# A change to a kernel

A Trainium2 kernel in raw Bass. Each change is traced through the code before it is run; then its result is given, and at the end why.

## The inputs

From the reference program:

~~~python
kernel_name = 'mk_prb_d1_jaxref_r4_58ec1c'
~~~

The reference program's inputs, by name, type and shape:

~~~text
L0_attn_inputs_q: float32 [16, 512, 256]
L0_attn_Wq: float32 [256, 256]
L0_attn_bq: float32 [256]
L0_attn_Wk: float32 [256, 256]
L0_attn_bk: float32 [256]
L0_attn_Wv: float32 [256, 256]
L0_attn_bv: float32 [256]
L0_attn_Wo: float32 [256, 256]
L0_attn_bo: float32 [256]
L0_ffn_w_in: float32 [1024, 256]
L0_ffn_w_out: float32 [256, 512]
L0_ffn_w1: float32 [1024, 256]
L0_ffn_w2: float32 [8, 256, 512]
L0_ffn_wg: float32 [2, 256]
L0_ffn_we: float32 [8, 256]
L0_ffn_gb: float32 [2]
L0_ffn_eb: float32 [8]
~~~

## The kernel

This version passes the check below. Parts that the changes do not touch are left out, as marked.

~~~python
import numpy as np
import concourse.bass as bass
from concourse import mybir
from contextlib import ExitStack
def layer_program(nc, x, w_k, w_v, w_q, w_o, w_in, w_out, w_exp, w_rt, b_q, b_kl, b_vo,
                  c_stay, c_round, out):
    f32, f32r, bf16, i32 = mybir.dt.float32, mybir.dt.float32r, mybir.dt.bfloat16, mybir.dt.int32
    ALU = mybir.AluOpType
    ACT = mybir.ActivationFunctionType
    AX = mybir.AxisListType.X
    P = 128
    B, S, D = 16, 512, 256
    N = B * S
    TB = S // P
    DC = D // P
    HC = 4
    E = 8
    NCLS = 12
    PAIRS = [(j, i) for j in range(4) for i in range(j + 1, 4)]
    NSLOT = 32
    TILES = (N + NCLS * (P - 1)) // P
    NH = (TILES + TB - 1) // TB
    NT = NH * TB
    GT = 2 * TB
    NG = (TILES + GT - 1) // GT
    LAST_TILES = TILES - (NG - 1) * GT
    CAP = N + P
    SENT = NCLS * CAP
    ROWS = SENT + P
    H1 = 512
    W1 = 2 * 1024
    UNIT = E * HC * D // B
    KS = 7
    EPS_LN, EPS_N = 1e-5, 1e-6
    h_d = nc.dram_tensor("h_d", (ROWS, H1), f32, kind="Internal").ap()
    tab_d = nc.dram_tensor("tab_d", (ROWS, 4), i32, kind="Internal").ap()
    ctx = ExitStack()
    with ctx:
        def sb(name, shape, dt):
            return ctx.enter_context(nc.sbuf_tensor(name, shape, dt))
        def sem(name):
            return ctx.enter_context(nc.semaphore(name))
        def pair(name, shape):
            return sb(name + "_hi", shape, f32r), sb(name + "_lo", shape, f32r)
        KL = D + 10
# ... lines 46 to 52 left out
        xt = sb("xt", [P, TB, D], f32)
        res = sb("res", [P, TB, D], f32)
        xn = xt
        xnT_hi, xnT_lo = pair("xnT", [P, DC, S])
# ... lines 57 to 59 left out
        phik = sb("phik", [P, TB, D], f32)
# ... lines 61 to 67 left out
        NROW = 16 + 4 * NSLOT
        stay = sb("stay", [P, 2 * P + DC * 32 + NROW + 11], f32)
        ident = stay[:, 0:P]
# ... lines 71 to 128 left out
        idx_cur = sb("idx_cur", [P, 2, TB], i32)
        hs = [phik[:, 0:2, :].rearrange("p t d -> p (t d)"), phik[:, 2:4, :].rearrange("p t d -> p (t d)"),
              expt[:, 0, :], expt[:, 1, :]]
        hb = [xt[:, 0:2, :].rearrange("p t d -> p (t d)"), xt[:, 2:4, :].rearrange("p t d -> p (t d)"),
              kb[:, 0:2, :].rearrange("p t d -> p (t d)"), kb[:, 2:4, :].rearrange("p t d -> p (t d)")]
        hT = [phiq[:, n, :].rearrange("p (j k) -> p j k", j=HC) for n in range(2)]
        rh_hi = [xnT_hi[:, n, :].rearrange("p (j k) -> p j k", j=HC) for n in range(2)] + [h_hi[:, n, :].rearrange("p (j k) -> p j k", j=HC) for n in range(2)]
# ... lines 136 to 148 left out
        bank = [ctx.enter_context(nc.psum_tensor(f"bank{i}", [P, 512], f32)) for i in range(8)]
# ... lines 150 to 169 left out
        t_done = sem("t_done")
# ... lines 171 to 173 left out
        hid_done = sem("hid_done")
        rh_done = sem("rh_done")
# ... lines 176 to 180 left out
        y_done = sem("y_done")
        info_done = sem("info_done")
        thi = sem("thi")
# ... lines 184 to 192 left out
        mhi_rdy = sem("mhi_rdy")
        kvT_rdy = sem("kvT_rdy")
        xn_rdy = sem("xn_rdy")
        tlo = sem("tlo")
        kb_rdy = sem("kb_rdy")
        phik_rdy = sem("phik_rdy")
        phiq_rdy = sem("phiq_rdy")
# ... lines 200 to 208 left out
        qn_rdy = sem("qn_rdy")
        qlo_rdy = sem("qlo_rdy")
        mlo_rdy = sem("mlo_rdy")
        base_rdy = sem("base_rdy")
# ... lines 213 to 221 left out
        res_rdy = sem("res_rdy")
        hlo_rdy = sem("hlo_rdy")
        row_st = sem("row_st")
        hs_st = sem("hs_st")
# ... lines 226 to 237 left out
        def wait(e, s, n):
            if not isinstance(n, int) or n > 0:
                e.wait_ge(s, n)
        def wait_apart(e, s, n):
            wait(e, s, n)
            if not isinstance(n, int):
                e.sem_inc(passed, 1)
        def rows_of(engine, first, n):
            return nc.values_load_multi_w_load_instructions(at_i[:, bass.ds(first, n)], [engine], min_val=0, max_val=SENT,
                                                            skip_runtime_bounds_check_because="tile_list sums one slot or none for each tile")[1]
        def first_row(b):
            return isinstance(b, int) and b == 0
        def rounds(e, body, n):
            body(0, False)
            with e.Fori(1, n - 1) as i:
                body(i, False)
            body(n - 1, True)
        def flat(buf):
            return buf[:, :, :].rearrange("p t n -> p (t n)")
        def by_chunk(cols, n):
            return cols.rearrange("p (c n) -> p c n", n=n)
# ... lines 259 to 272 left out
        def out_rows(b):
            return out[bass.ds(b * S, S), :].rearrange("(t p) d -> p t d", p=P)
        def x_rows(b):
            return x[bass.ds(b, 1), :, :].rearrange("o (t p) d -> p (o t) d", p=P)
        def mm3(e, to, w_hi, w_lo, m_hi_, m_lo_, first_, last_, free=False):
            e.matmul(to, w_hi, m_hi_, start=first_, stop=False, skip_group_check=free)
            e.matmul(to, w_hi, m_lo_, start=False, stop=False, skip_group_check=free)
            return e.matmul(to, w_lo, m_hi_, start=False, stop=last_, skip_group_check=free)
        def pieces(e, at, t, first):
            for i in range(first, first + 2):
                e.dma_start(hb[t][32 * i:32 * i + 32, :].rearrange("p (b f) -> p b f", b=TB),
                            h_d[bass.ds(at, P), i * P:(i + 1) * P].rearrange("(b p) f -> p b f", b=TB)).then_inc(h_ld[t], 16)
        @block.sync
        def _(sp):
            sp.dma_start(xt[:, :, :], x[0, :, :].rearrange("(t p) d -> p t d", p=P)).then_inc(x_ld, 16)
            def loads(done, pairs, stage):
                for to, of in [(buf, of) for buf, of, _, _ in stage] + pairs:
                    sp.dma_start(to, of).then_inc(done, 16)
# ... lines 291 to 298 left out
            sp.dma_start(tab_d[SENT:ROWS, :], fill[:, 0, :]).then_inc(fill_st, 16)
            def load(b, last):
                if not last:
                    sp.wait_ge(t_done, DC * (b + 1))
                    sp.dma_start(xt[:, :, :], x_rows(b + 1)).then_inc(x_ld, 16)
                if first_row(b):
                    sp.wait_ge(ffn_split, 1)
                else:
                    wait_apart(sp, base_rdy, DC * b)
                    sp.dma_start(out_rows(b - 1), res[:, :, :]).then_inc(base_st, 16)
                    wait_apart(sp, base_st, 16 * b)
                sp.dma_start(res[:, :, :], x_rows(b)).then_inc(r_ld, 16)
                if first_row(b):
                    sp.wait_ge(w1_split, 1)
                    loads(out_w_ld, [], stage_out)
                    sp.wait_ge(ffn_split, 3)
                else:
                    sp.wait_ge(wexp_split, b)
                sp.dma_start(wstage[:, 0:UNIT], w_exp[:, bass.ds(b * UNIT + W1, UNIT)]).then_inc(w_ld, 16)
            rounds(sp, load, B)
            sp.wait_ge(zero_set, 1)
            sp.wait_ge(ends_rdy, 1)
            for n in range(NCLS + 1):
# ... lines 322 to 332 left out
            sp.wait_ge(fill_st, 16 * (NCLS + 1))
            sp.wait_ge(row_st, 16 * TB * B)
            sp.wait_ge(hs_st, 16 * TB * B)
            sp.wait_ge(t_done, DC * B)
            def tiles_in(q):
                wait_apart(sp, tab_ld, 16 * TB * q)
                rows_at = rows_of(mybir.EngineType.SP, q * TB, TB)
                for t in range(TB):
                    at = rows_at[t]
                    if first_row(q) and t == 2:
                        sp.wait_ge(qlo_rdy, DC * B)
                    wait_apart(sp, tr_done, TB * q + t - 3)
                    pieces(sp, at, t, 0)
                    sp.dma_start(tab[:, bass.ds(q * TB + t, 1), :].rearrange("p t w -> p (t w)"),
                                 tab_d[bass.ds(at, P), :]).then_inc(tab_ld, 16)
            tiles_in(0)
            sp.wait_ge(base_rdy, DC * B)
            sp.dma_start(out_rows(B - 1), res[:, :, :]).then_inc(base_st, 16)
            with sp.Fori(1, NH) as q:
                tiles_in(q)
        @block.tensor
        def _(pe):
            def transposes(b):
                pe.wait_ge(xn_rdy, b + 1)
                for c in range(DC):
                    for t in range(TB):
                        mm = pe.transpose(bank[2 + 2 * c][:, t * P:(t + 1) * P], xn[:, t, c * P:(c + 1) * P], ident)
                    mm.then_inc(t_done, 1)
            w1_hi = wexp_hi[:, 0:W1].rearrange("p (c n) -> p c n", c=DC)
            w1_lo = wexp_lo[:, 0:W1].rearrange("p (c n) -> p c n", c=DC)
            def hidden(j, banks):
                for half in range(2):
                    lo = half * 512 + j * P
                    for c in range(DC):
                        mm = mm3(pe, bank[banks[half]][:, :], win_hi[:, c, lo:lo + P], win_lo[:, c, lo:lo + P],
                                 xnT_hi[:, c, :], xnT_lo[:, c, :], c == 0, c == DC - 1)
                mm.then_inc(hid_done, 1)
            def routed(t, banks):
                for half in range(2):
                    for c in range(DC):
                        mm = mm3(pe, bank[banks[half]][:, :], xnT_hi[:, c, t * P:(t + 1) * P], xnT_lo[:, c, t * P:(t + 1) * P],
                                 w1_hi[:, c, half * H1:(half + 1) * H1], w1_lo[:, c, half * H1:(half + 1) * H1], c == 0, c == DC - 1)
                mm.then_inc(rh_done, 1)
            def batch(b, last):
                for t in range(TB):
# ... lines 378 to 421 left out
                W = NSLOT
# ... lines 423 to 454 left out
                for c in range(DC):
                    mm = pe.matmul(bank[(6, 2)[c]][:, :], spread[:, c, :], qn_hi[:, 1, :], start=True, stop=True)
                    mm.then_inc(nb_done, 1)
                pe.wait_ge(rg_rdy, TB * b + 3)
                hidden(2, (3, 7))
                if last:
                    pe.wait_ge(info_rdy, 1)
                    pe.wait_ge(rank_rd, B)
                    for n in range(3):
                        mm = pe.matmul(bank[5][0:1, n * NT:(n + 1) * NT], info[0:NT, n:n + 1], ident[0:NT, 0:NT],
                                       start=True, stop=True)
                    mm.then_inc(info_done, 1)
                pe.wait_ge(rg_rdy, TB * (b + 1))
                hidden(3, (0, 1))
                pe.wait_ge(mlo_rdy, b + 1)
                pe.wait_ge(qn_rdy, DC * (b + 1))
                if not last:
                    transposes(b + 1)
                def y(t):
                    return bank[5 + t // 2][:, (t % 2) * D:(t % 2 + 1) * D]
                pe.wait_ge(rank_rd, b + 1)
# ... lines 476 to 479 left out
                for js in ((0, 1), (2,)):
                    pe.wait_ge(hlo_rdy, HC * b + js[-1] + 1)
                    for t in range(TB):
                        for j in js:
                            mm3(pe, y(t), h_hi[:, j, t * P:(t + 1) * P], h_lo[:, j, t * P:(t + 1) * P],
                                wout_hi[:, j, :], wout_lo[:, j, :], t % 2 == 0 and j == 0, False, True)
                pe.wait_ge(qlo_rdy, DC * (b + 1))
                pe.wait_ge(hlo_rdy, HC * (b + 1))
                for t in range(TB):
                    for c in range(DC):
# ... lines 490 to 493 left out
                    if t % 2 == 1:
                        mm.then_inc(y_done, 1)
            pe.wait_ge(kv_w_ld, 16 * 4)
            transposes(0)
            pe.wait_ge(w_split, 1)
            rounds(pe, batch, B)
            pe.wait_ge(wexp_split, B)
# ... lines 501 to 503 left out
            expert_regs = [nc.alloc_registers(f"expert{n}", [mybir.EngineType.PE]) for n in range(2 * GT)]
            def experts_in(q, half):
                nc.regs_load(expert_regs[2 * TB * half:2 * TB * (half + 1)],
                             experts_i[:, bass.ds(q * TB, TB), :].rearrange("p t n -> p (t n)"))
            def group(g, last):
                tiles = LAST_TILES if last else GT
                for t in range(tiles):
                    at = [nc.snap(r, [mybir.EngineType.PE], min_val=0, max_val=(E - 1) * HC * D)
                          for r in expert_regs[2 * t:2 * t + 2]]
                    wait(pe, ysum, GT * g + t - 7)
                    if first_row(g) and t in (5, 6):
                        pe.wait_ge(base_rdy, DC * B - 6 + t)
                    pe.wait_ge(tlo2, GT * g + t + 1)
                    for n in range(2):
# ... lines 518 to 522 left out
                        if n == 0 and t % TB == 0 and not last:
                            experts_in(2 * g + t // TB + 1, 1 - t // TB)
                    mm.then_inc(sw_done, 1)
            experts_in(0, 0)
            rounds(pe, group, NG)
        @block.scalar
        def _(act):
            def high_parts(stage):
                for buf, _, hi, _ in stage:
                    act.copy(hi, buf).then_inc(w_round, 1)
            def t_high(b):
                for c in range(DC):
                    act.wait_ge(t_done, DC * b + c + 1)
                    wait(act, hid_done, HC * b)
                    wait(act, rh_done, TB * b)
                    act.copy(xnT_hi[:, c, :], bank[2 + 2 * c][:, :]).then_inc(thi, 1)
            def silu(b, j, gate_bank):
                act.wait_ge(hid_done, HC * b + j + 1)
                wait(act, hlo_rdy, HC * b + j - 1)
                act.activation(gated[:, j % 2, :], bank[gate_bank][:, :], ACT.Silu).then_inc(sil_rdy, 1)
            def high(b, j):
                act.wait_ge(gate_rdy, HC * b + j + 1)
                act.copy(h_hi[:, j, :], gated[:, j % 2, :]).then_inc(hhi_rdy, 1)
            def routed_silu(b, t, gate_bank):
                act.wait_ge(rh_done, TB * b + t + 1)
                act.activation(hs[t], bank[gate_bank][:, :], ACT.Silu).then_inc(rsil_rdy, 1)
            def batch(b, last):
                if first_row(b):
                    act.wait_ge(w_split, 2)
                    act.wait_ge(const_set, 1)
                for i in range(2):
                    act.wait_ge(v_done, 2 * b + i + 1)
                    wait(act, acc_done, b)
                    act.copy(v[:, 2 * i:2 * i + 2, :, 0:P],
                             bank[7 if i == 0 else 0][:, :].rearrange("p (t c n) -> p t c n", t=2, c=DC)).then_inc(v_rdy, 1)
                    act.wait_ge(kb_rdy, TB * b + 2 * i + 2)
                    wait(act, hs_st, 16 * TB * b)
                    src = kb[:, 2 * i:2 * i + 2, :].rearrange("p t n -> p (t n)")
                    act.activation(expt[:, i, :], src, ACT.Relu, scale=-1.0).then_inc(neg_rdy, 1)
                    act.wait_ge(neg_rdy, 4 * b + i + 1)
                    act.activation(expt[:, i, :], expt[:, i, :], ACT.Exp, scale=-1.0).then_inc(ek_rdy, 1)
                act.wait_ge(lg_rdy, b + 1)
                act.activation(ex[:, :, :], lg[:, :, :], ACT.Exp).then_inc(ex_rdy, 1)
                for o in range(DC):
                    act.wait_ge(q_done, DC * b + o + 1)
                    act.wait_ge(phik_rdy, 2 * b + o + 1)
                    act.activation(expt[:, o, :], bank[4 + o][:, :], ACT.Relu, bias=nbq[:, o:o + 1], scale=-1.0).then_inc(neg_rdy, 1)
                    act.activation(relut[:, o, :], bank[4 + o][:, :], ACT.Relu, bias=bq[:, o:o + 1])
                    act.wait_ge(neg_rdy, 4 * b + o + 3)
                    act.activation(expt[:, o, :], expt[:, o, :], ACT.Exp, scale=-1.0).then_inc(eq_rdy, 1)
                wait(act, y_done, DC * b)
                if first_row(b):
                    act.wait_ge(w1_split, 2)
                silu(b, 0, 6)
                high(b, 0)
                silu(b, 1, 0)
                high(b, 1)
                act.wait_ge(acc_done, b + 1)
                act.wait_ge(phiq_rdy, DC * (b + 1))
                routed_silu(b, 0, 3)
                act.wait_ge(kvt_done, b + 1)
                act.copy(kvT[:, :, :].rearrange("p c n -> p (c n)"), bank[2][:, 0:DC * P]).then_inc(kvT_rdy, 1)
                routed_silu(b, 1, 0)
                routed_silu(b, 2, 3)
                act.wait_ge(m_done, b + 1)
                act.copy(m_hi[:, :, :].rearrange("p c n -> p (c n)"), bank[4][:, :]).then_inc(mhi_rdy, 1)
                routed_silu(b, 3, 0)
                for c in range(DC):
                    act.wait_ge(qn_rdy, DC * b + c + 1)
                    act.copy(qn_hi[:, c, :], qn[:, c, :]).then_inc(qhi_rdy, 1)
                silu(b, 2, 3)
                high(b, 2)
                silu(b, 3, 0)
                high(b, 3)
                if not last:
                    t_high(b + 1)
            act.wait_ge(kv_w_ld, 16 * 4)
            high_parts(stage_kv)
            act.wait_ge(q_w_ld, 16 * 4)
            high_parts(stage_q)
            t_high(0)
            act.wait_ge(in_w_ld, 16 * 2)
            high_parts(stage_in)
            act.wait_ge(w1_ld, 16 * 2)
            high_parts(stage_w1[:1])
            rounds(act, batch, B)
            def high_tile(t, g):
                act.wait_ge(tr_done, GT * g + t + 1)
                wait(act, sw_done, GT * g + t - 3)
                act.copy(rh_hi[t % TB], hT[t % 2]).then_inc(thi2, 1)
            def group(g, last):
                tiles = LAST_TILES if last else GT
                if not last:
                    rows_at = rows_of(mybir.EngineType.Activation, g * GT + TB, GT)
                for t in range(tiles):
                    if not first_row(g) or t > 0:
                        if first_row(g) and t == 2:
                            act.wait_ge(y_done, DC * B)
                        high_tile(t, g)
                    if not last:
                        pieces(act, rows_at[t], t % TB, 2)
            act.wait_ge(infoi_rdy, 1)
            act.wait_ge(zero_st, 16 * (NCLS + 1))
            act.wait_ge(hs_st, 16 * TB * B)
            act.wait_ge(t_done, DC * B)
            rows_at = rows_of(mybir.EngineType.Activation, 0, TB)
            for t in range(2):
                pieces(act, rows_at[t], t, 2)
            act.wait_ge(hid_done, HC * B)
            act.wait_ge(rh_done, TB * B)
            high_tile(0, 0)
            act.wait_ge(qlo_rdy, DC * B)
# ... lines 635 to 638 left out
        def _(dve):
            LN_LINKS, RT_LINKS = 2, 21
            PER = LN_LINKS + RT_LINKS
            state = [0, 0]
            def start(n):
                state[:] = n, 0
            def link(ins):
                ins.then_inc(v_link, 1)
                state[1] += 1
                dve.wait_ge(v_link, state[0] + state[1])
            def norm(b):
                dve.wait_ge(x_ld, 16 * (b + 1))
                for t in range(TB):
                    ins = dve.bn_stats(stats[:, t, :], xt[:, t, :])
                link(ins)
                if not isinstance(b, int):
                    dve.sem_inc(passed, 1)
                for t in range(TB):
                    ins = dve.bn_aggr(mv[:, t, :], stats[:, t, :])
                link(ins)
                dve.tensor_scalar(var[:, :], mv[:, :, 1], EPS_LN, None, ALU.add).then_inc(var_rdy, 1)
            def normalise(b):
                dve.wait_ge(rstd_rdy, b + 1)
                for t in range(TB):
                    ins = dve.tensor_scalar(xn[:, t, :], xt[:, t, :], mv[:, t, 0:1], rstd[:, t:t + 1], ALU.subtract, ALU.mult)
                ins.then_inc(xn_rdy, 1)
            def t_low(b):
                for c in range(DC):
                    dve.wait_ge(thi, DC * b + c + 1)
                    dve.tensor_tensor(xnT_lo[:, c, :], bank[2 + 2 * c][:, :], xnT_hi[:, c, :].bitcast(f32), ALU.subtract).then_inc(tlo, 1)
            def logits_in(b):
                dve.wait_ge(kb_rdy, TB * (b + 1))
                link(dve.tensor_tensor(lmax[:, :, 0], lg[:, :, 0], lg[:, :, 1], ALU.max))
                link(dve.tensor_reduce(lmax[:, :, 1:3], lg[:, :, 2:10].rearrange("p t (g e) -> p t g e", g=2), AX, ALU.max))
                dve.tensor_tensor(lg[:, :, 0:2], lg[:, :, 0:2], lmax[:, :, 0:1].broadcast_to([P, TB, 2]), ALU.subtract)
                l8 = lg[:, :, 2:10].rearrange("p t (g e) -> p t g e", g=2)
                dve.tensor_tensor(l8, l8, lmax[:, :, 1:3].unsqueeze(3).broadcast_to([P, TB, 2, 4]), ALU.subtract).then_inc(lg_rdy, 1)
            wj = w4[:, :, :].unsqueeze(3).broadcast_to([P, TB, 4, 4])
            wi = w4[:, :, :].unsqueeze(2).broadcast_to([P, TB, 4, 4])
# ... lines 678 to 705 left out
            def ranks_in(b):
                dve.wait_ge(rt_done, b + 1)
                dve.tensor_tensor(rank[:, :, :], rank_bank, run[:, :].unsqueeze(1).broadcast_to([P, TB + 1, NSLOT]),
                                  ALU.add).then_inc(rank_rd, 1)
            def table_rows(b):
                wait(dve, row_st, 16 * TB * b)
                wait(dve, hs_st, 16 * TB * b)
                dve.wait_ge(rank_rd, b + 1)
                wts = rows[:, :, :].bitcast(f32)
                q = cmq[:, :, :, :].rearrange("p t j i -> p t (j i)")
                dve.tensor_copy(run[:, :], rank[:, TB, :])
                link(dve.tensor_tensor(cmq[:, :, :, :], cmp[:, :, :, :], wj, ALU.mult))
                dve.tensor_tensor(rank[:, 0:TB, :], rank[:, 0:TB, :], oh[:, :, :], ALU.mult)
                link(dve.tensor_reduce(wts[:, :, 1], q, AX, ALU.add))
                dve.tensor_reduce(pos[:, :], rank[:, 0:TB, :], AX, ALU.add)
                link(dve.tensor_tensor(cmq[:, :, :, :], cmp[:, :, :, :], wi, ALU.mult))
                routed_gate(b, 0, 4)
                dve.tensor_copy(pos_i[:, :], pos[:, :])
                dve.tensor_copy(rows[:, :, 0], tok[:, :])
                link(dve.tensor_reduce(wts[:, :, 2], q, AX, ALU.add))
                dve.tensor_scalar(tok[:, :], tok[:, :], float(S), None, ALU.add).then_inc(row_rdy, 1)
            def gate(b, j, up_bank):
                dve.wait_ge(sil_rdy, HC * b + j + 1)
                dve.tensor_tensor(gated[:, j % 2, :], gated[:, j % 2, :], bank[up_bank][:, :], ALU.mult).then_inc(gate_rdy, 1)
            def routed_gate(b, t, up_bank):
                dve.wait_ge(rsil_rdy, TB * b + t + 1)
                dve.tensor_tensor(hs[t], hs[t], bank[up_bank][:, :], ALU.mult).then_inc(rg_rdy, 1)
            def batch(b, last):
                start(LN_LINKS + PER * b)
                def k_in(t):
                    dve.wait_ge(k_done, TB * b + t + 1)
                    dve.tensor_tensor(kb[:, t, :], bank[t][:, 0:D], bk, ALU.add)
                    dve.tensor_tensor(lg[:, t, :], bank[t][:, D:KL], brt, ALU.add).then_inc(kb_rdy, 1)
                def phi_k(i):
                    dve.wait_ge(ek_rdy, 2 * b + i + 1)
                    wait(dve, acc_done, b)
                    wait(dve, hs_st, 16 * TB * b)
                    dve.scalar_tensor_tensor(phik[:, 2 * i:2 * i + 2, :].rearrange("p t n -> p (t n)"),
                                             kb[:, 2 * i:2 * i + 2, :].rearrange("p t n -> p (t n)"), 0.0,
                                             expt[:, i, :], ALU.max, ALU.add).then_inc(phik_rdy, 1)
                for t in range(TB):
                    k_in(t)
                phi_k(0)
                logits_in(b)
                phi_k(1)
                probabilities(b)
                wait(dve, rt_done, b)
                best_two(b)
                if first_row(b):
                    dve.wait_ge(ffn_split, 2)
                for o in range(DC):
                    dve.wait_ge(eq_rdy, DC * b + o + 1)
                    wait(dve, nb_done, 3 * (b - 1) + 1)
                    dve.tensor_tensor(phiq[:, o, :], expt[:, o, :], relut[:, o, :], ALU.add).then_inc(phiq_rdy, 1)
                acc = bank[2][:, 0:DC * (P + 1)].rearrange("p (c n) -> p c n", c=DC)
# ... lines 761 to 780 left out
                    dve.wait_ge(rank_rd, B)
                    dve.tensor_copy(ends, rank[0:1, TB, :]).then_inc(ends_rdy, 1)
                table_rows(b)
                routed_gate(b, 1, 1)
                dve.wait_ge(nb_done, 3 * b + 1)
                dve.tensor_scalar(rn, bank[6][:, 0:P], EPS_N, None, ALU.max).then_inc(kstep, 1)
                dve.wait_ge(kstep, KS * b + 4)
# ... lines 788 to 794 left out
                                  own_block.unsqueeze(2).broadcast_to([P, TB, P]), ALU.mult).then_inc(rn_rdy, 1)
                if last:
                    tile_list()
                else:
                    norm(b + 1)
                routed_gate(b, 2, 7)
                dve.wait_ge(mhi_rdy, b + 1)
                mflat = "p c n -> p (c n)"
                dve.tensor_tensor(m_lo[:, :, :].rearrange(mflat), bank[4][:, :], m_hi[:, :, :].rearrange(mflat).bitcast(f32),
                                  ALU.subtract).then_inc(mlo_rdy, 1)
                routed_gate(b, 3, 1)
                for c in range(DC):
                    dve.wait_ge(nb_done, 3 * b + 2 + c)
                    dve.tensor_tensor(qn[:, c, :], phiq[:, c, :], bank[(6, 2)[c]][:, :], ALU.mult).then_inc(qn_rdy, 1)
                if not last:
                    normalise(b + 1)
                gate(b, 2, 7)
                for c in range(DC):
                    dve.wait_ge(qhi_rdy, DC * b + c + 1)
                    dve.tensor_tensor(qn_lo[:, c, :], qn[:, c, :], qn_hi[:, c, :].bitcast(f32), ALU.subtract).then_inc(qlo_rdy, 1)
                if last:
                    dve.wait_ge(info_done, 1)
                    dve.tensor_copy(experts_i.rearrange("p t n -> p n t"), bank[5][0:1, 0:2 * NT].rearrange("p (n t) -> p n t", n=2))
                    dve.tensor_copy(at_i, bank[5][0:1, 2 * NT:3 * NT]).then_inc(infoi_rdy, 1)
                gate(b, 3, 1)
                if not last:
                    t_low(b + 1)
                if last:
                    for t in range(2):
                        transposed(t, 0)
                    for t in range(2):
                        low(t, 0)
                dve.wait_ge(res_rdy, b + 1)
                for n in range(2):
                    dve.wait_ge(y_done, DC * b + n + 1)
                    two = res[:, 2 * n:2 * n + 2, :].rearrange("p t d -> p (t d)")
                    dve.tensor_tensor(two, two, bank[5 + n][:, :], ALU.add).then_inc(base_rdy, 1)
            def tile_list():
                dve.wait_ge(v_link, LN_LINKS + PER * (B - 1) + RT_LINKS)
                steps = [0]
                def step(ins):
                    ins.then_inc(t_link, 1)
                    steps[0] += 1
                    dve.wait_ge(t_link, steps[0])
                step(dve.scalar_tensor_tensor(cnt_i[:, :], run[:, :], float(P - 1), slot_row, ALU.add, ALU.subtract))
                step(dve.tensor_single_scalar(cnt_i[:, :], cnt_i[:, :], 7, ALU.arith_shift_right))
                dve.memset(sums[:, :, 0:NSLOT], 0.0)
                step(dve.tensor_copy(sums[:, 0, NSLOT:], cnt_i[:, :]))
                a, k = 0, 1
                while k < NSLOT:
                    step(dve.tensor_tensor(sums[:, 1 - a, NSLOT:], sums[:, a, NSLOT:],
                                           sums[:, a, NSLOT - k:2 * NSLOT - k], ALU.add))
                    a, k = 1 - a, 2 * k
                first, end = sums[:, a, NSLOT - 1:2 * NSLOT - 1], sums[:, a, NSLOT:]
                step(dve.tensor_scalar(memb[:, :], first, part, None, ALU.is_le))
                step(dve.scalar_tensor_tensor(memb[:, :], end, part, memb[:, :], ALU.is_gt, ALU.mult))
                dve.tensor_tensor(memt[:, 0, :], memb[:, :], slot_ea, ALU.mult)
                dve.tensor_tensor(memt[:, 1, :], memb[:, :], slot_eb, ALU.mult)
                step(dve.scalar_tensor_tensor(memt[:, 2, :], first, -float(P), slot_rel, ALU.mult, ALU.add))
                step(dve.scalar_tensor_tensor(memt[:, 2, :], memt[:, 2, :], part128, memb[:, :], ALU.add, ALU.mult))
                step(dve.tensor_reduce(info[:, 0:3], memt, AX, ALU.add))
                dve.tensor_scalar(info[:, 2:3], info[:, 2:3], float(SENT), None, ALU.add).then_inc(info_rdy, 1)
            def low_parts(stage, n):
                for buf, _, hi, lo in stage:
                    n += 1
                    dve.wait_ge(w_round, n)
                    ins = dve.tensor_tensor(lo, buf, hi.bitcast(f32), ALU.subtract)
                ins.then_inc(w_split, 1)
            def transposed(t, g):
                dve.wait_ge(h_ld[t % TB], 64 * (2 * g + t // TB + 1))
                wait(dve, tlo2, GT * g + t - 1)
                dve.transpose(hT[t % 2].rearrange("p j (b k) -> p b j k", b=TB),
                              hb[t % TB].rearrange("p (b j k) -> p b j k", b=TB, j=HC)).then_inc(tr_done, 1)
            def low(t, g):
                dve.wait_ge(thi2, GT * g + t + 1)
                dve.tensor_tensor(rh_lo[t % TB], hT[t % 2], rh_hi[t % TB].bitcast(f32), ALU.subtract).then_inc(tlo2, 1)
            dve.memset(triones[:, 1, :], 1.0)
            dve.memset(v[:, :, :, P:P + 1], 1.0)
            start(0)
            norm(0)
            normalise(0)
            low_parts(stage_kv, 0)
            t_low(0)
            low_parts(stage_q, len(stage_kv))
            dve.wait_ge(q_w_ld, 16 * 4)
            dve.wait_ge(kv_w_ld, 16 * 4)
# ... lines 881 to 888 left out
            def add(t, g, n):
                wts = cur[:, t // TB, t % TB, :].bitcast(f32)
                if n == 0:
                    dve.tensor_scalar(ring[t], bank[t][:, 0:D], wts[:, 1:2], None, ALU.mult).then_inc(ystep, 1)
                else:
                    dve.scalar_tensor_tensor(ring[t], bank[t][:, D:2 * D], wts[:, 2:3], ring[t],
                                             ALU.mult, ALU.add).then_inc(ysum, 1)
            def ahead(step, t, g, last):
                if not last or t < LAST_TILES:
                    if t < GT:
                        step(t, g)
                    else:
                        step(t - GT, g + 1)
            def group(g, last):
                tiles = LAST_TILES if last else GT
                for t in range(tiles):
                    wait(dve, out_st[t], 16 * g)
                    dve.wait_ge(cur_rdy, 2 * g + t // TB + 1)
                    dve.wait_ge(sw_done, GT * g + t + 1)
                    add(t, g, 0)
                    ahead(low, t + 3, g, last)
                    dve.wait_ge(ystep, GT * g + t + 1)
                    add(t, g, 1)
                    ahead(transposed, t + 4, g, last)
# ... lines 913 to 919 left out
        def _(pool):
# ... lines 921 to 925 left out
            def reciprocal_root(b):
                pool.wait_ge(var_rdy, b + 1)
                pool.tensor_tensor(rstd[:, :], var[:, :], mhalf[:, :], ALU.pow).then_inc(rstd_rdy, 1)
            def low(j, n, hhi, hlo):
                pool.wait_ge(hhi, n + 1)
                for half in range(2):
                    cols = slice(half * 256, half * 256 + 256)
                    ins = pool.tensor_tensor(h_lo[:, j, cols], gated[:, j % 2, cols], h_hi[:, j, cols].bitcast(f32), ALU.subtract)
                ins.then_inc(hlo, 1)
            def split(n, to, cols):
                wait_apart(pool, w_ld, 16 * (n + 1))
                half = cols // 2
                for k in range(2):
                    ins = pool.tensor_copy(wexp_hi[:, bass.ds(to + k * half, half)], wstage[:, k * half:(k + 1) * half])
                ins.then_inc(g_link, 1)
                pool.wait_ge(g_link, n + 1)
                for k in range(2):
                    ins = pool.tensor_tensor(wexp_lo[:, bass.ds(to + k * half, half)], wstage[:, k * half:(k + 1) * half],
                                             wexp_hi[:, bass.ds(to + k * half, half)].bitcast(f32), ALU.subtract)
                ins.then_inc(wexp_split, 1)
            def batch(b, last):
                def scatter(d, src, t, done):
                    pool.indirect_dma_start(d, bass.IndirectOffsetOnAxis(ap=pos_i[:, t:t + 1], axis=0), src, None).then_inc(done, 16)
                pool.wait_ge(r_ld, 16 * (b + 1))
                for t in range(TB):
                    ins = pool.tensor_tensor(res[:, t, :], res[:, t, :], bo, ALU.add)
                ins.then_inc(res_rdy, 1)
                split(b, b * UNIT + W1, UNIT)
                if last:
                    pool.wait_ge(wexp_split, B)
                    pool.memset(zeros, 0.0).then_inc(zero_set, 1)
                low(0, HC * b, hhi_rdy, hlo_rdy)
                low(1, HC * b + 1, hhi_rdy, hlo_rdy)
                if first_row(b):
                    pool.wait_ge(fill_st, 16 * (NCLS + 1))
                wait_apart(pool, row_rdy, b + 1)
                for t in range(TB):
                    scatter(tab_d, rows[:, t, :], t, row_st)
                if not last:
                    reciprocal_root(b + 1)
                for t in range(TB):
                    wait_apart(pool, rg_rdy, TB * b + t + 1)
                    scatter(h_d, hs[t], t, hs_st)
                low(2, HC * b + 2, hhi_rdy, hlo_rdy)
                low(3, HC * b + 3, hhi_rdy, hlo_rdy)
            reciprocal_root(0)
            def cut_in(of, n):
                return [of[:, k * 256:(k + 1) * 256] for k in range(n)]
            def low_part(buf, hi, lo, done):
                for b_, h_, l_ in zip(cut_in(buf, 4), cut_in(hi, 4), cut_in(lo, 4)):
                    ins = pool.tensor_tensor(l_, b_, h_.bitcast(f32), ALU.subtract)
                ins.then_inc(done, 1)
            def high_part(buf, hi):
                for b_, h_ in zip(cut_in(buf, 4), cut_in(hi, 4)):
                    ins = pool.tensor_copy(h_, b_)
                ins.then_inc(pool_set, 1)
# ... lines 982 to 996 left out
            def entries(g, half):
                wait_apart(pool, tab_ld, 16 * TB * (2 * g + half + 1))
                for t in range(TB):
                    wait_apart(pool, out_st[TB * half + t], 16 * g)
                pool.tensor_copy(cur[:, half, :, :], tab[:, bass.ds((2 * g + half) * TB, TB), :]).then_inc(cur_rdy, 1)
                wait_apart(pool, cur_rdy, 2 * g + half + 1)
                pool.tensor_copy(idx_cur[:, half, :], cur[:, half, :, 0]).then_inc(idxc_rdy, 1)
            def scatter(g, t):
                if t % TB == 0:
                    wait_apart(pool, idxc_rdy, 2 * g + t // TB + 1)
                wait_apart(pool, ysum, GT * g + t + 1)
                pool.indirect_dma_start(out, bass.IndirectOffsetOnAxis(ap=idx_cur[:, t // TB, t % TB:t % TB + 1], axis=0), ring[t], None,
                                        bounds_check=N - 1, oob_is_err=False, compute_op=ALU.add).then_inc(out_st[t], 16)
            def group(g, last):
                for t in range(LAST_TILES if last else GT):
                    scatter(g, t)
                    if not last and t == 1:
                        entries(g, 1)
                    if not last and t == 5:
                        entries(g + 1, 0)
# ... lines 1017 to 1021 left out
def constants():
    P, D, N = 128, 256, 8192
    p = np.arange(P)
    ident = np.eye(P, dtype=np.float32)
# ... lines 1026 to 1030 left out
    spread = np.ascontiguousarray(np.tile(heads.transpose(2, 1, 0), (4, 1, 1)))
# ... lines 1032 to 1044 left out
def kernel(**inputs):
    import concourse.bacc as bacc
    from concourse.bass_utils import run_bass_kernel_spmd
    a = {k: np.asarray(v) for k, v in inputs.items()}
    def chunks(w):
        k, n = w.shape
        return np.ascontiguousarray(w.reshape(k // 128, 128, n).transpose(1, 0, 2))
    def every(b):
        return np.ascontiguousarray(np.broadcast_to(b, (128, b.size)))
    w1 = a["L0_ffn_w1"].reshape(2, 4, 4, 32, 256).transpose(0, 2, 1, 3, 4).reshape(1024, 256)
    w1 = chunks(w1.T).reshape(128, -1)
    w2 = np.ascontiguousarray(a["L0_ffn_w2"].transpose(0, 2, 1).reshape(8, 4, 128, 256).transpose(2, 0, 1, 3)).reshape(128, -1)
    arrays = {
        "x": a["L0_attn_inputs_q"],
        "w_k": chunks(a["L0_attn_Wk"]),
        "w_v": chunks(a["L0_attn_Wv"]),
        "w_q": chunks(a["L0_attn_Wq"]),
        "w_o": chunks(a["L0_attn_Wo"]),
        "w_in": chunks(a["L0_ffn_w_in"].T),
        "w_out": chunks(a["L0_ffn_w_out"].T),
        "w_exp": np.concatenate([w1, w2], 1),
        "w_rt": chunks(np.concatenate([a["L0_ffn_wg"], a["L0_ffn_we"]], 0).T),
        "b_q": np.ascontiguousarray(a["L0_attn_bq"].reshape(2, 128).T),
        "b_kl": every(np.concatenate([a["L0_attn_bk"], a["L0_ffn_gb"], a["L0_ffn_eb"]])),
        "b_vo": every(np.concatenate([a["L0_attn_bv"], a["L0_attn_bo"]])),
# ... lines 1070 to 1073 left out
    args = [nc.dram_tensor(k, v.shape, mybir.dt.from_np(v.dtype), kind="ExternalInput").ap() for k, v in arrays.items()]
    args.append(nc.dram_tensor("out", (8192, 256), mybir.dt.float32, kind="ExternalOutput").ap())
    layer_program(nc, *args)
    got = run_bass_kernel_spmd(nc, [arrays], core_ids=[0]).results[0]["out"]
    return got.reshape(16, 512, 256)
~~~

## The check

Each version is built for the chip and then run in the instruction-level simulator with its race detector on. The run must end, and the outputs must be finite and agree with the reference within bounds. A version can fail by a data race, a semaphore race, a deadlock, NaN or inf, wrong values, a read of memory that it has not written, or a refusal by the build. The simulator fills memory that was never written with NaN and refuses most reads of bytes that still belong to an earlier tile.

## Change 1, to the kernel above

~~~diff
--- before.py
+++ after.py
@@ -34,6 +34,7 @@
     EPS_LN, EPS_N = 1e-5, 1e-6
     h_d = nc.dram_tensor("h_d", (ROWS, H1), f32, kind="Internal").ap()
     tab_d = nc.dram_tensor("tab_d", (ROWS, 4), i32, kind="Internal").ap()
+    xn_d = nc.dram_tensor("xn_d", (S, D), f32, kind="Internal").ap()
     ctx = ExitStack()
     with ctx:
         def sb(name, shape, dt):
@@ -129,6 +130,8 @@
         idx_cur = sb("idx_cur", [P, 2, TB], i32)
         hs = [phik[:, 0:2, :].rearrange("p t d -> p (t d)"), phik[:, 2:4, :].rearrange("p t d -> p (t d)"),
               expt[:, 0, :], expt[:, 1, :]]
+        xn_blocks = xt[:, :, :].rearrange("p t d -> p (t d)").rearrange("p (b c k) -> p b c k", c=DC, k=32)
+        xT = phik[:, :, :].rearrange("p t d -> p (t d)").rearrange("p (c s) -> p c s", c=DC)
         hb = [xt[:, 0:2, :].rearrange("p t d -> p (t d)"), xt[:, 2:4, :].rearrange("p t d -> p (t d)"),
               kb[:, 0:2, :].rearrange("p t d -> p (t d)"), kb[:, 2:4, :].rearrange("p t d -> p (t d)")]
         hT = [phiq[:, n, :].rearrange("p (j k) -> p j k", j=HC) for n in range(2)]
@@ -193,6 +196,9 @@
         mhi_rdy = sem("mhi_rdy")
         kvT_rdy = sem("kvT_rdy")
         xn_rdy = sem("xn_rdy")
+        xn_st = sem("xn_st")
+        xn_ld = sem("xn_ld")
+        xT_rdy = sem("xT_rdy")
         tlo = sem("tlo")
         kb_rdy = sem("kb_rdy")
         phik_rdy = sem("phik_rdy")
@@ -299,7 +305,10 @@
             sp.dma_start(tab_d[SENT:ROWS, :], fill[:, 0, :]).then_inc(fill_st, 16)
             def load(b, last):
                 if not last:
-                    sp.wait_ge(t_done, DC * (b + 1))
+                    if first_row(b):
+                        sp.wait_ge(t_done, DC)
+                    else:
+                        wait_apart(sp, xT_rdy, 2 * b)
                     sp.dma_start(xt[:, :, :], x_rows(b + 1)).then_inc(x_ld, 16)
                 if first_row(b):
                     sp.wait_ge(ffn_split, 1)
@@ -315,6 +324,13 @@
                 else:
                     sp.wait_ge(wexp_split, b)
                 sp.dma_start(wstage[:, 0:UNIT], w_exp[:, bass.ds(b * UNIT + W1, UNIT)]).then_inc(w_ld, 16)
+                if not last:
+                    wait_apart(sp, xn_rdy, b + 2)
+                    sp.dma_start(xn_d.rearrange("(t p) d -> p t d", p=P), xn[:, :, :]).then_inc(xn_st, 16)
+                    wait_apart(sp, xn_st, 16 * (b + 1))
+                    for i in range(4):
+                        sp.dma_start(xt[32 * i:32 * i + 32, :, :].rearrange("p t d -> p (t d)").rearrange("p (b f) -> p b f", f=D // 4),
+                                     xn_d[:, i * (D // 4):(i + 1) * (D // 4)].rearrange("(b p) f -> p b f", p=32)).then_inc(xn_ld, 16)
             rounds(sp, load, B)
             sp.wait_ge(zero_set, 1)
             sp.wait_ge(ends_rdy, 1)
@@ -333,7 +349,7 @@
             sp.wait_ge(fill_st, 16 * (NCLS + 1))
             sp.wait_ge(row_st, 16 * TB * B)
             sp.wait_ge(hs_st, 16 * TB * B)
-            sp.wait_ge(t_done, DC * B)
+            sp.wait_ge(xT_rdy, 2 * (B - 1))
             def tiles_in(q):
                 wait_apart(sp, tab_ld, 16 * TB * q)
                 rows_at = rows_of(mybir.EngineType.SP, q * TB, TB)
@@ -352,11 +368,12 @@
                 tiles_in(q)
         @block.tensor
         def _(pe):
-            def transposes(b):
-                pe.wait_ge(xn_rdy, b + 1)
+            def first_transposes():
+                pe.wait_ge(xn_rdy, 1)
                 for c in range(DC):
                     for t in range(TB):
-                        mm = pe.transpose(bank[2 + 2 * c][:, t * P:(t + 1) * P], xn[:, t, c * P:(c + 1) * P], ident)
+                        x_c = xn[:, t, :].rearrange("p (i c k) -> p c i k", i=4, c=DC)[:, c, :, :]
+                        mm = pe.transpose(bank[2 + 2 * c][:, t * P:(t + 1) * P], x_c, ident)
                     mm.then_inc(t_done, 1)
             w1_hi = wexp_hi[:, 0:W1].rearrange("p (c n) -> p c n", c=DC)
             w1_lo = wexp_lo[:, 0:W1].rearrange("p (c n) -> p c n", c=DC)
@@ -466,10 +483,6 @@
                     mm.then_inc(info_done, 1)
                 pe.wait_ge(rg_rdy, TB * (b + 1))
                 hidden(3, (0, 1))
-                pe.wait_ge(mlo_rdy, b + 1)
-                pe.wait_ge(qn_rdy, DC * (b + 1))
-                if not last:
-                    transposes(b + 1)
                 def y(t):
                     return bank[5 + t // 2][:, (t % 2) * D:(t % 2 + 1) * D]
                 pe.wait_ge(rank_rd, b + 1)
@@ -483,6 +496,7 @@
                         for j in js:
                             mm3(pe, y(t), h_hi[:, j, t * P:(t + 1) * P], h_lo[:, j, t * P:(t + 1) * P],
                                 wout_hi[:, j, :], wout_lo[:, j, :], t % 2 == 0 and j == 0, False, True)
+                pe.wait_ge(mlo_rdy, b + 1)
                 pe.wait_ge(qlo_rdy, DC * (b + 1))
                 pe.wait_ge(hlo_rdy, HC * (b + 1))
                 for t in range(TB):
@@ -494,7 +508,7 @@
                     if t % 2 == 1:
                         mm.then_inc(y_done, 1)
             pe.wait_ge(kv_w_ld, 16 * 4)
-            transposes(0)
+            first_transposes()
             pe.wait_ge(w_split, 1)
             rounds(pe, batch, B)
             pe.wait_ge(wexp_split, B)
@@ -530,12 +544,16 @@
             def high_parts(stage):
                 for buf, _, hi, _ in stage:
                     act.copy(hi, buf).then_inc(w_round, 1)
+            def first_high():
+                for c in range(DC):
+                    act.wait_ge(t_done, c + 1)
+                    act.copy(xnT_hi[:, c, :], bank[2 + 2 * c][:, :]).then_inc(thi, 1)
             def t_high(b):
-                for c in range(DC):
-                    act.wait_ge(t_done, DC * b + c + 1)
-                    wait(act, hid_done, HC * b)
-                    wait(act, rh_done, TB * b)
-                    act.copy(xnT_hi[:, c, :], bank[2 + 2 * c][:, :]).then_inc(thi, 1)
+                act.wait_ge(xT_rdy, 2 * b)
+                act.wait_ge(hid_done, HC * b)
+                act.wait_ge(rh_done, TB * b)
+                for c in range(DC):
+                    act.copy(xnT_hi[:, c, :], xT[:, c, :]).then_inc(thi, 1)
             def silu(b, j, gate_bank):
                 act.wait_ge(hid_done, HC * b + j + 1)
                 wait(act, hlo_rdy, HC * b + j - 1)
@@ -600,7 +618,7 @@
             high_parts(stage_kv)
             act.wait_ge(q_w_ld, 16 * 4)
             high_parts(stage_q)
-            t_high(0)
+            first_high()
             act.wait_ge(in_w_ld, 16 * 2)
             high_parts(stage_in)
             act.wait_ge(w1_ld, 16 * 2)
@@ -624,7 +642,7 @@
             act.wait_ge(infoi_rdy, 1)
             act.wait_ge(zero_st, 16 * (NCLS + 1))
             act.wait_ge(hs_st, 16 * TB * B)
-            act.wait_ge(t_done, DC * B)
+            act.wait_ge(xT_rdy, 2 * (B - 1))
             rows_at = rows_of(mybir.EngineType.Activation, 0, TB)
             for t in range(2):
                 pieces(act, rows_at[t], t, 2)
@@ -662,10 +680,26 @@
                 for t in range(TB):
                     ins = dve.tensor_scalar(xn[:, t, :], xt[:, t, :], mv[:, t, 0:1], rstd[:, t:t + 1], ALU.subtract, ALU.mult)
                 ins.then_inc(xn_rdy, 1)
+            def first_low():
+                for c in range(DC):
+                    dve.wait_ge(thi, c + 1)
+                    dve.tensor_tensor(xnT_lo[:, c, :], bank[2 + 2 * c][:, :], xnT_hi[:, c, :].bitcast(f32), ALU.subtract).then_inc(tlo, 1)
+            def x_transposed(b, half):
+                if half == 0:
+                    dve.wait_ge(xn_ld, 64 * b)
+                    dve.wait_ge(hs_st, 16 * TB * b)
+                dve.transpose(xT[:, :, half * 256:half * 256 + 256].rearrange("p c (b k) -> p b c k", k=32),
+                              xn_blocks[:, 8 * half:8 * half + 8, :, :]).then_inc(xT_rdy, 1)
             def t_low(b):
                 for c in range(DC):
                     dve.wait_ge(thi, DC * b + c + 1)
-                    dve.tensor_tensor(xnT_lo[:, c, :], bank[2 + 2 * c][:, :], xnT_hi[:, c, :].bitcast(f32), ALU.subtract).then_inc(tlo, 1)
+                    dve.tensor_tensor(xnT_lo[:, c, :], xT[:, c, :], xnT_hi[:, c, :].bitcast(f32), ALU.subtract).then_inc(tlo, 1)
+            def base(b):
+                dve.wait_ge(res_rdy, b + 1)
+                for n in range(2):
+                    dve.wait_ge(y_done, DC * b + n + 1)
+                    two = res[:, 2 * n:2 * n + 2, :].rearrange("p t d -> p (t d)")
+                    dve.tensor_tensor(two, two, bank[5 + n][:, :], ALU.add).then_inc(base_rdy, 1)
             def logits_in(b):
                 dve.wait_ge(kb_rdy, TB * (b + 1))
                 link(dve.tensor_tensor(lmax[:, :, 0], lg[:, :, 0], lg[:, :, 1], ALU.max))
@@ -743,8 +777,14 @@
                     dve.scalar_tensor_tensor(phik[:, 2 * i:2 * i + 2, :].rearrange("p t n -> p (t n)"),
                                              kb[:, 2 * i:2 * i + 2, :].rearrange("p t n -> p (t n)"), 0.0,
                                              expt[:, i, :], ALU.max, ALU.add).then_inc(phik_rdy, 1)
+                if not first_row(b):
+                    if not last:
+                        norm(b + 1)
+                    base(b - 1)
                 for t in range(TB):
                     k_in(t)
+                    if t == 1 and not first_row(b) and not last:
+                        normalise(b + 1)
                 phi_k(0)
                 logits_in(b)
                 phi_k(1)
@@ -781,6 +821,8 @@
                     dve.wait_ge(rank_rd, B)
                     dve.tensor_copy(ends, rank[0:1, TB, :]).then_inc(ends_rdy, 1)
                 table_rows(b)
+                if first_row(b):
+                    norm(1)
                 routed_gate(b, 1, 1)
                 dve.wait_ge(nb_done, 3 * b + 1)
                 dve.tensor_scalar(rn, bank[6][:, 0:P], EPS_N, None, ALU.max).then_inc(kstep, 1)
@@ -795,8 +837,8 @@
                                   own_block.unsqueeze(2).broadcast_to([P, TB, P]), ALU.mult).then_inc(rn_rdy, 1)
                 if last:
                     tile_list()
-                else:
-                    norm(b + 1)
+                if first_row(b):
+                    normalise(1)
                 routed_gate(b, 2, 7)
                 dve.wait_ge(mhi_rdy, b + 1)
                 mflat = "p c n -> p (c n)"
@@ -806,8 +848,6 @@
                 for c in range(DC):
                     dve.wait_ge(nb_done, 3 * b + 2 + c)
                     dve.tensor_tensor(qn[:, c, :], phiq[:, c, :], bank[(6, 2)[c]][:, :], ALU.mult).then_inc(qn_rdy, 1)
-                if not last:
-                    normalise(b + 1)
                 gate(b, 2, 7)
                 for c in range(DC):
                     dve.wait_ge(qhi_rdy, DC * b + c + 1)
@@ -816,19 +856,18 @@
                     dve.wait_ge(info_done, 1)
                     dve.tensor_copy(experts_i.rearrange("p t n -> p n t"), bank[5][0:1, 0:2 * NT].rearrange("p (n t) -> p n t", n=2))
                     dve.tensor_copy(at_i, bank[5][0:1, 2 * NT:3 * NT]).then_inc(infoi_rdy, 1)
+                if not last:
+                    x_transposed(b + 1, 0)
                 gate(b, 3, 1)
                 if not last:
+                    x_transposed(b + 1, 1)
                     t_low(b + 1)
                 if last:
                     for t in range(2):
                         transposed(t, 0)
                     for t in range(2):
                         low(t, 0)
-                dve.wait_ge(res_rdy, b + 1)
-                for n in range(2):
-                    dve.wait_ge(y_done, DC * b + n + 1)
-                    two = res[:, 2 * n:2 * n + 2, :].rearrange("p t d -> p (t d)")
-                    dve.tensor_tensor(two, two, bank[5 + n][:, :], ALU.add).then_inc(base_rdy, 1)
+                    base(b)
             def tile_list():
                 dve.wait_ge(v_link, LN_LINKS + PER * (B - 1) + RT_LINKS)
                 steps = [0]
@@ -874,7 +913,7 @@
             norm(0)
             normalise(0)
             low_parts(stage_kv, 0)
-            t_low(0)
+            first_low()
             low_parts(stage_q, len(stage_kv))
             dve.wait_ge(q_w_ld, 16 * 4)
             dve.wait_ge(kv_w_ld, 16 * 4)
@@ -946,6 +985,8 @@
             def batch(b, last):
                 def scatter(d, src, t, done):
                     pool.indirect_dma_start(d, bass.IndirectOffsetOnAxis(ap=pos_i[:, t:t + 1], axis=0), src, None).then_inc(done, 16)
+                if not first_row(b) and not last:
+                    reciprocal_root(b + 1)
                 pool.wait_ge(r_ld, 16 * (b + 1))
                 for t in range(TB):
                     ins = pool.tensor_tensor(res[:, t, :], res[:, t, :], bo, ALU.add)
@@ -961,8 +1002,8 @@
                 wait_apart(pool, row_rdy, b + 1)
                 for t in range(TB):
                     scatter(tab_d, rows[:, t, :], t, row_st)
-                if not last:
-                    reciprocal_root(b + 1)
+                if first_row(b):
+                    reciprocal_root(1)
                 for t in range(TB):
                     wait_apart(pool, rg_rdy, TB * b + t + 1)
                     scatter(h_d, hs[t], t, hs_st)
@@ -1049,21 +1090,23 @@
     def chunks(w):
         k, n = w.shape
         return np.ascontiguousarray(w.reshape(k // 128, 128, n).transpose(1, 0, 2))
+    def blocks(w):
+        return np.ascontiguousarray(w.reshape(4, 2, 32, -1).transpose(0, 2, 1, 3).reshape(128, 2, -1))
     def every(b):
         return np.ascontiguousarray(np.broadcast_to(b, (128, b.size)))
     w1 = a["L0_ffn_w1"].reshape(2, 4, 4, 32, 256).transpose(0, 2, 1, 3, 4).reshape(1024, 256)
-    w1 = chunks(w1.T).reshape(128, -1)
+    w1 = blocks(w1.T).reshape(128, -1)
     w2 = np.ascontiguousarray(a["L0_ffn_w2"].transpose(0, 2, 1).reshape(8, 4, 128, 256).transpose(2, 0, 1, 3)).reshape(128, -1)
     arrays = {
         "x": a["L0_attn_inputs_q"],
-        "w_k": chunks(a["L0_attn_Wk"]),
-        "w_v": chunks(a["L0_attn_Wv"]),
-        "w_q": chunks(a["L0_attn_Wq"]),
+        "w_k": blocks(a["L0_attn_Wk"]),
+        "w_v": blocks(a["L0_attn_Wv"]),
+        "w_q": blocks(a["L0_attn_Wq"]),
         "w_o": chunks(a["L0_attn_Wo"]),
-        "w_in": chunks(a["L0_ffn_w_in"].T),
+        "w_in": blocks(a["L0_ffn_w_in"].T),
         "w_out": chunks(a["L0_ffn_w_out"].T),
         "w_exp": np.concatenate([w1, w2], 1),
-        "w_rt": chunks(np.concatenate([a["L0_ffn_wg"], a["L0_ffn_we"]], 0).T),
+        "w_rt": blocks(np.concatenate([a["L0_ffn_wg"], a["L0_ffn_we"]], 0).T),
         "b_q": np.ascontiguousarray(a["L0_attn_bq"].reshape(2, 128).T),
         "b_kl": every(np.concatenate([a["L0_attn_bk"], a["L0_ffn_gb"], a["L0_ffn_eb"]])),
         "b_vo": every(np.concatenate([a["L0_attn_bv"], a["L0_attn_bo"]])),
~~~

### Trace

**Step 1. Hunks in order.**
- DRAM `xn_d` (512, 256) is added.
- `xn_blocks` is a view of `xt` as [P,16,2,32]. `xT` is a view of `phik` as [P,2,512].
- Semaphores `xn_st`, `xn_ld`, `xT_rdy` are added.
- SP `load`: the x load waits `xT_rdy` instead of `t_done`. At the end come a store of `xn`, a wait, and four loads back into `xt`. The tail waits `xT_rdy`.
- PE: `first_transposes` runs for batch 0 only. The waits on `mlo_rdy` and `qn_rdy` before `transposes(b + 1)` go. `mlo_rdy` returns after the first `y` matmuls.
- ACT: `first_high` reads banks 2 and 4; `t_high` reads `xT`. The tail wait is changed.
- DVE: `first_low`, `x_transposed`, `t_low` from `xT`, and `base(b-1)` at the start of the next batch. `norm` and `normalise` move.
- Pool: `reciprocal_root` moves.
- Host: `blocks(w)` is used for weights contracted with x.

**Step 2. Layout.** The loads give `xt[32i+p, 64b+f] = xn[32b+p, 64i+f]`, with f = 32c+k. The DVE transposes 32×32 blocks, as the Trainium skill on VectorE states, so partition 32i+k, chunk c, column 32b+p holds `xn[32b+p, 64i+32c+k]`. `blocks` does `reshape(4, 2, 32, -1).transpose(0, 2, 1, 3)`, so row 32i+k, chunk c holds weight row 64i+32c+k. They agree. `first_transposes` selects (i, k) for fixed c and puts it at partition 32i+k, which also agrees. k, v, q, in, w1 and rt are all changed; `w_o`, `w_out` and w2 contract other data. Values are consistent.

**Step 3. Operands.** Both sides of the DVE transpose are [P,8,2,32], the same rank as the existing `transposed` form. Output strides are b 32, c 512, k 1. The PE operand is [P,4,32] with 128 elements, one partition dim and later steps inside the row. The four DMA pieces use leading partitions 32i with contiguous runs of 64 floats. No printed rule is broken.

**Step 4. SP counts.** Load(0): `t_done` 2, x(1) loaded, `x_ld` 32. At the end it waits `xn_rdy` 2, stores, waits `xn_st` 16, and loads to `xn_ld` 64. DVE waits `xn_ld` 64·1 in `x_transposed(1, 0)`. Load(7) waits `xT_rdy` 14, made in DVE batch 6; it ends at `xn_st` 128 and `xn_ld` 512, and `x_transposed(8)` waits 512. Load(14) ends with `xn_ld` 960. The tail waits `xT_rdy` 30 = 2·15. Could the next store overwrite `xn_d` while it is read? The next load waits `xT_rdy`, which follows the full `xn_ld` count. The reload of `xt` follows the full `xn_st` count. Both close.

**Step 5. `xT` over `phik`.** `hs[0]` and `hs[1]` lie in `phik`. `dve.wait_ge(hs_st, 16 * TB * b)` with argument b+1 demands all of this batch's scatters. Next, `phi_k` overwrites `xT`: `t_low` has waited for both `thi`, so the ACT reads are over, and its own reads precede on DVE, with `ek_rdy` waits between. ACT rewrites `xnT_hi` only after `hid_done` 4b and `rh_done` 4b. This closes.

**Step 6. Deadlock?** In batch 0, `norm(1)` needs `x_ld` 32, issued early. `normalise(1)` needs `rstd_rdy` 2; Pool reaches it after `row_rdy` 1, emitted by `table_rows`. In batch 7, `norm(8)` needs `x_ld` 144 from load(7), whose `xT_rdy` 14 came in batch 6. `base(6)` needs `y_done` 14 and `res_rdy` 7, both from batch 6. Load(7) needs `base_rdy` 14, which that `base(6)` supplies. `normalise(8)` follows `k_in(1)`, with Pool's root at batch start. In batch 15 `base(14)` gives 30 and `base(15)` gives 32. `x_transposed` waits for scatters needing `rg_rdy` 4(b+1), already issued before it. No cycle is seen.

**Step 7. Links.** Batch 0 spends 21 + 2, and batches 1 to 14 spend 2 + 21, all 23 = `PER`. Batch 15 spends 21, matching the `tile_list` wait. `mv`, `var` and `rstd` are rewritten only after the preceding `normalise`, whose `rstd_rdy` wait covers Pool's read of `var`. This closes.

**Step 8. The removed PE waits.** Which accesses did `mlo_rdy` and `qn_rdy` guard?
- Bank 4: read by `m_lo`. The moved `pe.wait_ge(mlo_rdy, b + 1)` still precedes the next batch.
- Bank 2: read by `qn` c = 1. `qlo_rdy` 2(b+1) comes after it and is waited before the batch ends.
- Bank 6: `qn` c = 0 reads `bank[(6, 2)[c]]`, all 512 columns. `y(t)` is `bank[5 + t // 2]`, so t = 2 and 3 write bank 6, in the first `js = (0, 1)` pass.

**Step 9. Is bank 6 still ordered?** Before that pass PE waits `rg_rdy` 4(b+1), `rank_rd` b+1 and `hlo_rdy` 4b+2. For b = 1: 8, 2, 6. `rg_rdy` 8 is raised by `routed_gate(b, 3, 1)`, the DVE instruction group just before the `qn` loop. `rank_rd` is earlier. `hlo_rdy` 6 is Pool's `low(1, ...)`, fed by `high(b, 1)`, far earlier than `qn`. None implies `qn_rdy` 3. `hlo_rdy` 4b+3 would, through `gate(b, 2, 7)` after `qn`, but it guards only `js = (2,)`. `qlo_rdy` comes later still. So PE may write bank 6 with `start` while DVE reads it.

**Step 10. Does duration help?** PE runs `hidden(3, (0, 1))` (12 matmuls) and the bank 5 part of `y` between, so DVE would often be done. That is timing, not a semaphore order. The Trainium skill on PSUM says a TensorE write and a VectorE read of one bank and quadrant must be guarded by semaphores, since the chip does not arbitrate. Four lines after `rank_rd` are left out; they are unchanged, and in the earlier code `qn_rdy` just above already covered bank 6. In the printed lines nothing covers it now.

**Step 11. `base` later, banks 5 and 6.** `base(b-1)` now reads them at the start of DVE batch b. `k_in` follows it, so any PE wait on this batch's `kb_rdy` or `phik_rdy` orders later writes. The PE projection lines are left out, so this stays open but secondary.

**Step 12. Weighing.** Layout, counts, `xt`, `xn_d` and `phik` reuse close. The removal of `qn_rdy` before `y` leaves bank 6 with a DVE read and a PE write that no printed wait orders, in every batch where left-out lines do not order them. The forecast is a data race on PSUM bank 6, found by the race detector even if values would come out right. The remaining doubt is the four unseen lines.

Verdict before the run: it fails with a data race (chance of passing: 17 in 100).

### Result

The version was refused by the build.

~~~text
AssertionError: matmul: the stationary operand (lhsT) lowers to [[1024, 128], [64, 4], [1, 32]], which must be a [K, M] pattern with exactly one free dimension (got 3 dims including the partition dim); slice or rearrange lhsT so its free dims merge (the compiler back end: "RHS AP can only have one free dimension")
  line 1119, in kernel: layer_program(nc, *args)
  line 369, in layer_program: @block.tensor
  line 511, in _: first_transposes()
  line 376, in first_transposes: mm = pe.transpose(bank[2 + 2 * c][:, t * P:(t + 1) * P], x_c, ident)
~~~

## Trying a fix

The message says that the stationary operand must have exactly one free dimension. `x_c` takes four runs of 32 columns at step 64, so it lowers to [64, 4] and [1, 32] beyond the partition dim, and those two cannot merge. The change set this off with its `x_c` line; the old slice `c * P:(c + 1) * P` was contiguous. Step 3 checked only the partition dim. A repair that leaves `blocks` and `xn_blocks` as they are has to keep row 32i+k of chunk c equal to feature 64i+32c+k. One transpose for each i does so: its 32 contiguous columns start at 64i+32c and land on bank partitions 32i to 32i+31. Steps 8 and 9 also name a removed `qn_rdy` order before `y` writes bank 6; count DC * b + 1 restores it.

~~~diff
--- before.py
+++ after.py
@@ -373,6 +373,7 @@
                 for c in range(DC):
                     for t in range(TB):
-                        x_c = xn[:, t, :].rearrange("p (i c k) -> p c i k", i=4, c=DC)[:, c, :, :]
-                        mm = pe.transpose(bank[2 + 2 * c][:, t * P:(t + 1) * P], x_c, ident)
+                        for i in range(4):
+                            at = 64 * i + 32 * c
+                            mm = pe.transpose(bank[2 + 2 * c][32 * i:32 * i + 32, t * P:(t + 1) * P], xn[:, t, at:at + 32], ident)
                     mm.then_inc(t_done, 1)
             w1_hi = wexp_hi[:, 0:W1].rearrange("p (c n) -> p c n", c=DC)
@@ -487,4 +488,5 @@
                     return bank[5 + t // 2][:, (t % 2) * D:(t % 2 + 1) * D]
                 pe.wait_ge(rank_rd, b + 1)
+                pe.wait_ge(qn_rdy, DC * b + 1)
                 if first_row(b):
                     pe.wait_ge(ffn_split, 3)
~~~

Each stationary slice is now 32 contiguous columns, and each output starts on a 32-partition boundary, so the operand has one free dim and the layout is unchanged. `t_done` still rises once per chunk, on its last transpose. The `qn_rdy` wait orders the read of bank 6 and cannot block, since `qn` needs nothing from `y`. The main risk is that the build refuses a transpose into a column tile; races over left-out lines remain possible. A pass is more likely than not. Chance of passing: 72 in 100.

The patched version was refused by the build.

~~~text
DOES NOT COMPILE: (Matmult: I-548)Source Kernel "kernel:"File "kernel.py",line 377 [INTERNAL_ERROR] [NCC_IBIR151] PSUM partition on transpose matrix multiplication outputs must be 0, got partition 32 instead!
[cut]
~~~

### A second try, on top of the first

The message about free dimensions is gone, so that cause was right, but the patch fell short: its output form breaks another build rule. At line 377 the build says that a transpose matrix multiplication must start at PSUM partition 0, and it got 32. That is `32 * i` for i = 1; i = 2 and 3 would meet it too. The rule is for transpose mode. A plain matmul computes `lhsT.T @ rhs`, which with `ident` as `rhs` gives the same transposed block, and the Trainium skill's TensorE page allows its output at partitions 32j to 32j+31. The `info` matmuls against `ident` already work so. A repair can leave transpose mode and keep the 32-column slices. A new feature order would need the view, loads and `blocks` rewritten as well.

~~~diff
--- before.py
+++ after.py
@@ -375,5 +375,6 @@
                         for i in range(4):
                             at = 64 * i + 32 * c
-                            mm = pe.transpose(bank[2 + 2 * c][32 * i:32 * i + 32, t * P:(t + 1) * P], xn[:, t, at:at + 32], ident)
+                            mm = pe.matmul(bank[2 + 2 * c][32 * i:32 * i + 32, t * P:(t + 1) * P], xn[:, t, at:at + 32], ident,
+                                           start=True, stop=True)
                     mm.then_inc(t_done, 1)
             w1_hi = wexp_hi[:, 0:W1].rearrange("p (c n) -> p c n", c=DC)
~~~

Each matmul sums one value times 1.0 and zeros, so partition 32i+k again gets feature 64i+32c+k. Every `start` clears bits and not data, and nothing accumulates here, so earlier columns of the bank survive. The count of `t_done` is unchanged. The message stopped before any simulation, so a race or wrong values may still be hidden. The plain form should build, which makes a pass likely but not sure. Chance of passing: 75 in 100.

The patched version passed the check.

The run confirms that the plain matmuls build and that values and order hold in the simulator; the patched version was not run on a chip. The patch cures the fault; in `first_transposes` it gives up transpose mode and issues four matmuls for each former transpose. No run tested the `qn_rdy` wait alone. "Step 3 checked only the partition dim": it also counted 128 elements. "the view, loads and `blocks`": the feature order 64i+2k+c also gives one free dim, of step 2 and count 128, and it would leave the loads as they are.

## Why change 1 failed

The message itself gives the first rule: a stationary operand is `[K, M]` with exactly one free dimension. The old slice `xn[:, t, c * P:(c + 1) * P]` kept it as one run of 128. The second build rule is that a transpose output starts at PSUM partition 0, which the outputs over all 128 partitions kept. Before the change, the `qn_rdy` wait ahead of `transposes(b + 1)` protected bank 6.

On a chip. The build refuses this version, so no program exists and nothing reaches a chip.

The trace in hindsight. Step 3 went wrong. It wrote "The PE operand is [P,4,32] with 128 elements, one partition dim and later steps inside the row" and closed with "No printed rule is broken". It assumed that a stationary operand may have two free dims, though the shape was already in hand.

Steps 8 to 10 raised a second fault: no printed wait orders the `qn` read of `bank[6]` before `y(2)` writes it. The patched version restores that order with `pe.wait_ge(qn_rdy, DC * b + 1)`. The failing version was never simulated, so no run shows the race. Of the four lines left out there, the first try's diff shows two, a wait on `ffn_split` under `first_row(b)`; the other two are not printed. Step 12 forecast that race, though a build refusal precedes any race.

Step 8 says that `qlo_rdy` follows the bank 2 read, which holds.

To carry over. When a change feeds a matmul or transpose a rearranged stationary operand, write out its step and count pairs and see whether the free dims merge into one. For a transpose, check also that its output starts at PSUM partition 0. Do this before weighing any race, since a refusal comes first.
